# A change to a kernel

A Trainium2 kernel in raw Bass. Each change is traced through the code before it is run; then its result is given, and at the end why.

## The inputs

The reference program's inputs, by name, type and shape:

~~~text
x: float32 [4096, 128]
adj: float32 [4096, 4096]
L0_gnn_W: float32 [128, 128]
L0_gnn_b: float32 [128]
L1_gnn_gat_W: float32 [3, 128, 128]
L1_gnn_gat_a: float32 [3, 256, 1]
L1_gnn_edge_Wih: float32 [384, 128]
L1_gnn_edge_Whh: float32 [384, 128]
L1_gnn_edge_bih: float32 [384]
L1_gnn_edge_bhh: float32 [384]
L1_gnn_node_Wih: float32 [384, 128]
L1_gnn_node_Whh: float32 [384, 128]
L1_gnn_node_bih: float32 [384]
L1_gnn_node_bhh: float32 [384]
L2_gnn_W: float32 [128, 128]
L2_gnn_bias: float32 [128]
L2_gnn_b: float32 [1]
L3_gnn_evals: float32 [4096]
L3_gnn_t: float32 [1]
~~~

## The kernel

This version passes the check below. Parts that the changes do not touch are left out, as marked.

~~~python
from contextlib import ExitStack, contextmanager
import concourse.bass as bass
from concourse import mybir
ALU = mybir.AluOpType
ACT = mybir.ActivationFunctionType
F32 = mybir.dt.float32
BF16 = mybir.dt.bfloat16
I32 = mybir.dt.int32
AX_X = mybir.AxisListType.X
P = 128
N = 4096
D = 128
NT = N // P
HEADS = 3
RING = 4
LN_EPS = 1e-5
ALPHA = 0.2
BIG = float(2.0**100)
CH = 1024
# ... lines 20 to 29 left out
def wait_from(eng, sem, value):
    if not isinstance(value, int) or value > 0:
        eng.wait_ge(sem, value)
class Chain:
    def __init__(self, eng, sem):
        self.eng, self.sem, self.n = eng, sem, 0
# ... lines 36 to 39 left out
def build(nc, t_in, out, stop=99, force_signed=True):
    with ExitStack() as ctx:
        def sb(name, shape, dt=F32, c=ctx):
            return c.enter_context(nc.sbuf_tensor(name, shape, dt))
        live = []
        def sem(name):
            live.append(nc.alloc_semaphore(name=name))
            return live[-1]
# ... lines 48 to 51 left out
        ps = ctx.enter_context(nc.psum_tensor("banks", [P, 8, 512], F32))
        ident = sb("ident", [P, P])
        identb = sb("identb", [P, P], BF16)
        offdiag = sb("offdiag", [P, P])
        negdiag = sb("negdiag", [P, P])
# ... lines 57 to 73 left out
        def inverse_sqrt(dve, link, v, sq_in, sq_out, to_act, from_act):
# ... lines 75 to 77 left out
            link(nc.vector.tensor_tensor(tmp, sq_out, sq_out, ALU.mult))
            link(nc.vector.tensor_tensor(tmp, tmp, v, ALU.mult))
            link(nc.vector.tensor_scalar(tmp, tmp, -0.5, 1.5, ALU.mult, ALU.add))
            link(nc.vector.tensor_tensor(v, tmp, sq_out, ALU.mult))
        def norm_dve(dve, link, y, to_act, from_act):
# ... lines 83 to 86 left out
            link(nc.vector.tensor_scalar(rstd[:, :], mean[:, 1, :], LN_EPS, None, ALU.add))
            inverse_sqrt(dve, link, rstd[:, :], vc(4), vc(5), to_act, from_act)
            for t in range(NT):
                last = nc.vector.tensor_scalar(y[:, t * P:(t + 1) * P], y[:, t * P:(t + 1) * P],
                                               moments[:, 2 * t:2 * t + 1], rstd[:, t:t + 1],
                                               ALU.subtract, ALU.mult)
# ... lines 93 to 113 left out
        with ExitStack() as c01:
# ... lines 115 to 119 left out
            with ExitStack() as c0:
# ... lines 121 to 123 left out
                s_id0, s_id, s_w, s_x = sem("id_memset"), sem("id_ready"), sem("w0_in"), sem("x_in")
# ... lines 125 to 128 left out
                with nc.Block() as block:
                    @block.sync
                    def _(sp):
# ... lines 132 to 137 left out
                        sp.dma_start(x[:, :].rearrange("p (t c) -> p t c", c=P), x_node).then_inc(s_x, 16)
                        def load(t, u, r):
                            wait_from(sp, s_rowused, t - RING + 1)
                            sp.dma_start(ring[u][:, :], adj[bass.ts(t, P), :]).then_inc(s_row[u], 16)
                        tiles(sp, load, RING)
                    @block.gpsimd
                    def _(pool):
                        nc.gpsimd.memset(ident[:, :], 0.0).then_inc(s_id0, 1)
                        nc.gpsimd.memset(identb[:, :], 0.0).then_inc(s_id0, 1)
                        nc.gpsimd.memset(offdiag[:, :], 1.0).then_inc(s_id0, 1)
                        nc.gpsimd.memset(negdiag[:, :], 0.0).then_inc(s_id0, 1)
                        pool.wait_ge(s_id0, 4)
                        for m, fill in ((ident, 1.0), (identb, 1.0), (offdiag, 0.0), (negdiag, -BIG)):
# ... lines 151 to 153 left out
                    def _(pe):
                        pe.wait_ge(s_id, 4)
                        pe.wait_ge(s_x, 16)
# ... lines 157 to 181 left out
                    def _(dve):
                        dve.wait_ge(s_w, 96)
                        for q in range(NT // 4):
                            dve.wait_ge(s_h, q + 1)
                            nc.vector.tensor_tensor(
# ... lines 187 to 189 left out
                                ALU.add).then_inc(s_hev, 1)
                        def row_sum(t, u, r):
                            dve.wait_ge(s_row[u], r * 16 + 16)
                            nc.vector.tensor_reduce(rowsum[:, bass.ds(t, 1)], ring[u][:, :], AX_X,
                                                    ALU.add).then_inc(s_rowused, 1)
# ... lines 195 to 198 left out
                        link(nc.vector.tensor_scalar(rinv[:, :], rowsum[:, :], 1.0, None, ALU.add))
                        link(nc.vector.tensor_scalar(vc(0), rinv[:, :], 0.0, None, ALU.is_equal))
                        link(nc.vector.tensor_tensor(rinv[:, :], rinv[:, :], vc(0), ALU.add))
                        inverse_sqrt(dve, link, rinv[:, :], vc(4), vc(5), s_ta, s_fa)
                        link(nc.vector.tensor_scalar(vc(0), vc(0), -1.0, 1.0, ALU.mult, ALU.add))
                        link(nc.vector.tensor_tensor(rinv[:, :], rinv[:, :], vc(0), ALU.mult))
                        for t in range(NT):
                            last = nc.vector.tensor_scalar(g[:, t * P:(t + 1) * P], g[:, t * P:(t + 1) * P],
                                                           rinv[:, t:t + 1], None, ALU.mult)
# ... lines 208 to 211 left out
            with nc.Block() as block:
# ... lines 213 to 236 left out
                def _(dve):
                    tmp = col[:, 0:P]
                    def residual(t, u, r):
                        dve.wait_ge(s_agg, t + 1)
                        nc.vector.tensor_tensor(tmp, ps[:, u % 2, 0:D], g[:, bass.ts(t, P)],
                                                ALU.add).then_inc(s_ev, 1)
                        dve.wait_ge(s_ev, t + 1)
                        nc.vector.scalar_tensor_tensor(out=x[:, bass.ts(t, P)], in0=tmp, scalar=rinv[:, bass.ds(t, 1)],
                                                       in1=x[:, bass.ts(t, P)], op0=ALU.mult,
                                                       op1=ALU.add).then_inc(s_c, 1)
                        dve.wait_ge(s_c, t + 1)
                        nc.vector.bn_stats(stats[:, bass.ts(t, 6)], x[:, bass.ts(t, P)]).then_inc(s_c2, 1)
# ... lines 249 to 260 left out
        def gru(src, x, base, dst, wih, whh, bias, scale, own, steps, first_act=None, after_dve=None, sync=None):
# ... lines 262 to 290 left out
            def on_act(act):
                def body(q):
# ... lines 293 to 297 left out
                    nc.scalar.activation(rz3, pre3[:, :, 0:256], ACT.Tanh, scale=0.5).then_inc(s_rz, 1)
# ... lines 299 to 305 left out
            def on_dve(dve):
                def body(q):
                    dve.wait_ge(s_gate, q + 1)
                    nc.vector.tensor_tensor(pre3, ps[:, 2:6, :],
                                            bias[:, :].rearrange("p (a c) -> p a c", a=1).broadcast_to([P, 4, 512]),
                                            ALU.add).then_inc(s_pre, 1)
# ... lines 312 to 318 left out
                    link(nc.vector.tensor_scalar(rz[:, :], rz[:, :], 0.5, 0.5, ALU.mult, ALU.add))
                    link(nc.vector.tensor_tensor(cand3, rz3[:, :, 0:P], pre3[:, :, 384:512], ALU.mult))
                    nc.vector.tensor_tensor(cand3, cand3, pre3[:, :, 256:384], ALU.add).then_inc(s_nin, 1)
                    dve.wait_ge(s_n, q + 1)
                    x4 = x[:, bass.ts(q, 512)].rearrange("p (k c) -> p k c", c=P)
                    link(nc.vector.tensor_tensor(diff3, x4, cand3, ALU.subtract))
                    link(nc.vector.tensor_tensor(diff3, diff3, rz3[:, :, P:256], ALU.mult))
                    link(nc.vector.tensor_tensor(diff3, diff3, cand3, ALU.add))
                    for k in range(4):
                        t = q * 4 + k
                        last = nc.vector.scalar_tensor_tensor(
                            out=dst[:, bass.ts(t, P)], in0=diff[:, k * P:(k + 1) * P], scalar=scale[:, bass.ds(t, 1)],
                            in1=base[:, bass.ts(t, P)], op0=ALU.mult, op1=ALU.add)
                    link(last)
                    if after_dve is not None:
                        for k in range(4):
                            last = nc.vector.bn_stats(stats[:, bass.ts(q * 4 + k, 6)], dst[:, bass.ts(q * 4 + k, P)])
# ... lines 336 to 346 left out
        def gru_bias(dve, link, braw, bias):
            link(nc.vector.tensor_tensor(bias[:, 0:256], braw[:, 0:256], braw[:, 384:640], ALU.add))
            link(nc.vector.tensor_copy(bias[:, 256:384], braw[:, 256:384]))
            link(nc.vector.tensor_copy(bias[:, 384:512], braw[:, 640:768]))
        UC = 2 * HEADS * PARTS + 1
        UW = UC + 1
        with ExitStack() as c1:
# ... lines 354 to 357 left out
            with ExitStack() as ca:
# ... lines 359 to 421 left out
                with ExitStack() as cl:
# ... lines 423 to 428 left out
                    s_dz, s_pos, s_neg, s_ns, s_pn, s_rd = [sem(f"sums_{k}") for k in (
                        "diag_cleared", "positive", "negative", "ns_psum", "pn_psum", "read")]
                    with nc.Block() as block:
# ... lines 432 to 439 left out
                        def _(dve):
                            def masks(t, u, r):
                                dve.wait_ge(s_blk[u], r * 16 + 16)
                                d = ring[u][:, bass.ts(t, P)]
                                nc.vector.tensor_tensor(d, d, offdiag[:, :], ALU.mult).then_inc(s_dz, 1)
                                dve.wait_ge(s_dz, t + 1)
# ... lines 446 to 452 left out
                        def _(pe):
                            def sums(t, u, r):
                                pe.wait_ge(s_blk[u], r * 16 + 16)
                                pe.wait_ge(s_dz, t + 1)
# ... lines 457 to 461 left out
                                for m, (mask, ready) in enumerate(((pos[u], s_pos), (neg[u], s_neg))):
                                    pe.wait_ge(ready, t + 1)
                                    for j in range(NT):
                                        last = nc.tensor.matmul(ps[:, 2 + u, m * UC:(m + 1) * UC],
                                                                mask[:, j * P:(j + 1) * P],
# ... lines 467 to 471 left out
                        def _(act):
                            def keep(t, u, r):
                                act.wait_ge(s_ns, t + 1)
                                nc.scalar.copy(ns[:, bass.ts(t, P)], ps[:, u, 0:D])
                                act.wait_ge(s_pn, t + 1)
                                nc.scalar.copy(raw[:, bass.ts(t, 2 * UC)], ps[:, 2 + u, 0:2 * UC]).then_inc(s_rd, 1)
# ... lines 478 to 486 left out
                    with nc.Block() as block:
                        @block.vector
                        def _(dve):
# ... lines 490 to 494 left out
                            for m in range(2):
                                link(nc.vector.tensor_tensor(s4[:, :, m, :], r4[:, :, m, 12:18], r4[:, :, m, 6:12], ALU.add))
                                link(nc.vector.tensor_tensor(s4[:, :, m, :], s4[:, :, m, :], r4[:, :, m, 0:6], ALU.add))
                            e4 = esc[:, :].rearrange("p (s h t) -> p s h t", s=2, h=HEADS)
                            for h in range(HEADS):
                                for s in range(2):
                                    link(nc.vector.tensor_tensor(e4[:, s, h, :], s4[:, :, s, 2 * h],
                                                                 s4[:, :, 1 - s, 2 * h + 1], ALU.add))
                            link(nc.vector.tensor_scalar(sm[:, 0:192], esc[:, :], ALPHA, None, ALU.mult))
# ... lines 504 to 519 left out
                        def _(pe):
# ... lines 521 to 527 left out
                            for q in range(NT // 4):
                                if q >= 2:
                                    pe.wait_ge(s_pe_, q - 1)
                                for k in range(4):
                                    t = 4 * q + k
                                    last = nc.tensor.transpose(
                                        ps[:, q % 2, :].bitcast(BF16)[:, k * P:(k + 1) * P], pcol[:, t * P:(t + 1) * P],
                                        identb[:, :])
# ... lines 536 to 550 left out
                with ExitStack() as cg:
                    own = gru_buffers(cg, "edge")
                    wih, whh = sb("edge_wih", [P, 384], c=cg), sb("edge_whh", [P, 384], c=cg)
                    braw, bias = sb("edge_braw", [P, 768], c=cg), sb("edge_bias", [P, 512], c=cg)
                    s_in, s_b, s_fin, s_dn = sem("edge_in"), sem("edge_bias_ready"), sem("edge_done"), sem("edge_out")
                    pe_f, act_f, dve_f = gru(ns, x, x, ns, wih, whh, bias, diag, own, "edge")
                    with nc.Block() as block:
# ... lines 558 to 563 left out
                            sp.dma_start(edge_dram, ns[:, :]).then_inc(s_dn, 16)
                            sp.wait_ge(s_dn, 16)
                        @block.tensor
                        def _(pe):
                            pe.wait_ge(s_in, 48)
                            pe_f(pe)
                        @block.scalar
                        def _(act):
                            act_f(act)
                        @block.vector
                        def _(dve):
                            dve.wait_ge(s_in, 48)
                            gru_bias(dve, Chain(dve, s_b), braw, bias)
                            dve_f(dve)
                            nc.vector.tensor_copy(col[:, 0:1], diag[:, 0:1]).then_inc(s_fin, 1)
            if stop == 2:
                with ExitStack() as cd:
                    x = sb("dbg", [P, N], c=cd)
                    with nc.Block() as block:
                        @block.sync
                        def _(sp):
                            d = sem("dbg_in")
                            sp.dma_start(x[:, :], edge_dram).then_inc(d, 16)
                            sp.wait_ge(d, 16)
                            store_x(sp, x)
                return
            @contextmanager
            def only_if_signed(eng, signed):
                found = eng.alloc_register(f"negative_weights_{int(signed)}")
                eng.load(found, flag[0:1, 0:1])
                with eng.If_eq(found, int(signed)):
                    yield
            SLOTS, EXPD, WGT = 6, 3, 2
            with ExitStack() as cl:
                ebc = sb("ebc", [P, HEADS * N], c=cl)
                blk = [sb(f"at{i}", [P, N], c=cl) for i in range(2)]
                row = sb("row", [P, N], c=cl)
                score = sb("score", [P, SLOTS * CH], c=cl)
# ... lines 602 to 607 stand in the diff
                nrem = sb("nrem", [P, HEADS], c=cl)
                mx = sb("mx", [P, HEADS * NCH], c=cl)
                den = sb("den", [P, HEADS * NT * NCH], c=cl)
                iden = sb("iden", [P, HEADS], c=cl)
                es = [sb(f"es{i}", [P, D], c=cl) for i in range(2)]
                s_ebc, s_row, s_mask, s_top, s_top1, s_nm, s_den = [sem(f"gat_{k}") for k in (
# ... lines 614 to 622 stand in the diff
                    for t in range(start, 2):
                        body(t, t, 2)
                    with eng.Fori(1, NT // 2 - 1) as r:
                        body(r * 2, 0, 2)
                        body(r * 2 + 1, 1, 2)
                    body(NT - 2, 0, 1)
                    body(NT - 1, 1, 0)
                with nc.Block() as block:
                    @block.sync
                    def _(sp):
                        with only_if_signed(sp, False):
                            for h in range(HEADS):
                                sp.dma_start(ebc[:, h * N:(h + 1) * N],
                                             e_dram[h:h + 1, :].broadcast_to([P, N])).then_inc(s_ebc, 16)
                            def rows(t):
                                for c in range(NCH):
                                    wait_from(sp, s_top, t * Q - NCH + c + 1)
                                    sp.dma_start(row[:, c * CH:(c + 1) * CH],
                                                 adj[bass.ts(t, P), c * CH:(c + 1) * CH]).then_inc(s_row, 16)
                            def store(t, u):
                                sp.wait_ge(s_es, t + 1)
                                sp.dma_start(sup_dram[:, bass.ts(t, P)], es[u][:, :]).then_inc(s_eout[u], 16)
                            rows(0)
                            for u in range(2):
                                sp.dma_start(blk[u][:, :], adjT[u]).then_inc(s_blk[u], 16)
                            rows(1)
                            rows(2)
                            def load(t, u, left):
                                if left:
                                    rows(t + 1)
                                sp.wait_ge(s_b, (t - 1) * Q)
                                sp.dma_start(blk[u][:, :], adjT[t]).then_inc(s_blk[u], 16)
                                store(t - 2, u)
                            blocks(sp, load, start=2)
                            for u in range(2):
                                store(NT - 2 + u, u)
                            for u in range(2):
                                sp.wait_ge(s_eout[u], 16 * NT // 2)
                    @block.vector
                    def _(dve):
                        with only_if_signed(dve, False):
                            def row_mask(t):
                                dve.wait_ge(s_row, (t + 1) * 16 * NCH)
                                nc.vector.tensor_scalar(row[:, :], row[:, :], 0.0, -BIG, ALU.is_equal,
                                                        ALU.mult).then_inc(s_mask, 1)
                                dve.wait_ge(s_mask, t * 2 + 1)
                                d = row[:, bass.ts(t, P)]
                                nc.vector.tensor_tensor(d, d, negdiag[:, :], ALU.add).then_inc(s_mask, 1)
                            def row_piece(t, u, k):
                                h, c = k // NCH, k % NCH
                                slot = k % SLOTS
                                nc.vector.tensor_tensor_reduce(score[:, slot * CH:(slot + 1) * CH],
                                                               row[:, c * CH:(c + 1) * CH],
                                                               ebc[:, h * N + c * CH:h * N + (c + 1) * CH], 1.0, -3.0e38,
                                                               ALU.add, ALU.max, mx[:, k:k + 1]).then_inc(s_top, 1)
                                if c < NCH - 1:
                                    return
                                dve.wait_ge(s_top, t * Q + k + 1)
                                nc.vector.tensor_reduce(nrem[:, h:h + 1], mx[:, h * NCH:(h + 1) * NCH], AX_X,
                                                        ALU.max).then_inc(s_top1, 1)
                                dve.wait_ge(s_top1, t * HEADS + h + 1)
                                nc.vector.tensor_scalar(nmax[u][:, h:h + 1], nrem[:, h:h + 1], -BIG / 2, -1.0, ALU.max,
                                                        ALU.mult).then_inc(s_nm, 1)
                            def slot_free(t, k):
                                wait_from(dve, s_den, t * Q + k + 1 - SLOTS)
                            def max_parts(t, u):
                                dve.wait_ge(s_nm, (t + 1) * HEADS)
                                wait_from(dve, s_mtr, t)
                                src = nmax[u]
                                n = 0
                                for k in range(PARTS):
                                    s0 = PARTS + k
                                    part = mcol[:, s0:s0 + 2 * (P + KROWS) + 1:P + KROWS]
                                    ins = nc.vector.tensor_copy(part, src[:, :])
                                    if k == PARTS - 1:
                                        ins.then_inc(s_mcol, 1)
                                        break
                                    n += 1
                                    ins.then_inc(s_part, 1)
                                    dve.wait_ge(s_part, t * 4 + n)
                                    n += 1
# ... lines 704 to 719 stand in the diff
                                                        ALU.mult).then_inc(s_b, 1)
                            def combine(t, u):
                                dve.wait_ge(s_den, (t + 1) * Q)
                                wait_from(dve, s_es, t)
                                nc.vector.tensor_reduce(iden[:, :], den[:, bass.ds(t * Q, Q)]
                                                        .rearrange("p (h c) -> p h c", c=NCH), AX_X,
                                                        ALU.add).then_inc(s_e, 1)
                                dve.wait_ge(s_e, t * 5 + 1)
                                nc.vector.tensor_scalar(iden[:, :], iden[:, :], 1e-30, float(HEADS),
                                                        ALU.max, ALU.mult).then_inc(s_e, 1)
                                dve.wait_ge(s_e, t * 5 + 2)
                                nc.vector.reciprocal(iden[:, :], iden[:, :]).then_inc(s_e, 1)
                                dve.wait_ge(s_e, t * 5 + 3)
                                dve.wait_ge(s_num, (t + 1) * Q)
                                if not (isinstance(t, int) and t < 2):
                                    dve.wait_ge(s_eout[u], (t - u) * 8)
                                for h in range(HEADS):
                                    a = ps[:, 4 + u, h * D:(h + 1) * D]
                                    if h == 0:
                                        ins = nc.vector.tensor_scalar(es[u][:, :], a, iden[:, 0:1], None, ALU.mult)
                                    else:
                                        ins = nc.vector.scalar_tensor_tensor(out=es[u][:, :], in0=a,
                                                                             scalar=iden[:, h:h + 1], in1=es[u][:, :],
                                                                             op0=ALU.mult, op1=ALU.add)
                                    if h < HEADS - 1:
                                        ins.then_inc(s_e, 1)
# ... lines 746 to 753 stand in the diff
                                    last = nc.vector.memset(mcol[:, at:at + 1], 1.0)
                            last.then_inc(s_init, 1)
                            dve.wait_ge(s_init, 1)
                            dve.wait_ge(s_ebc, 16 * HEADS)
                            for t in range(2):
                                row_mask(t)
                                dve.wait_ge(s_mask, t * 2 + 2)
                                for k in range(Q):
# ... lines 762 to 768 stand in the diff
                                    for k in pieces:
                                        slot_free(t + 2, k)
                                    if q == 1 and left == 2:
                                        dve.wait_ge(s_mask, (t + 2) * 2 + 2)
                                    weigh(t, u, q)
                                    if q == 0 and not (isinstance(t, int) and t == 0):
                                        combine(t - 1, 1 - u)
                                    if q == 0 and left == 2:
                                        row_mask(t + 2)
# ... lines 778 to 784 stand in the diff
                                    combine(t, u)
                            blocks(dve, body)
                    @block.tensor
                    def _(pe):
                        with only_if_signed(pe, False):
                            def exponents(t, u, q):
# ... lines 791 to 801 stand in the diff
                                        j = c * TPC + b * 4 + k
                                        last = nc.tensor.matmul(ps[:, bank, k * P:(k + 1) * P], prow[:, j * P:(j + 1) * P],
                                                                mrow[u][:, h * P:(h + 1) * P], start=False, stop=True,
                                                                skip_group_check=True)
                                last.then_inc(s_x, 1)
                            def weighted_sum(t, u, q):
                                h, c = q // NCH, q % NCH
                                pe.wait_ge(s_b, t * Q + q + 1)
                                if q == 0:
                                    wait_from(pe, s_es, t - 1)
                                for k in range(TPC):
                                    j = c * TPC + k
                                    last = nc.tensor.matmul(ps[:, 4 + u, h * D:(h + 1) * D],
                                                            wgt[q % WGT][:, k * P:(k + 1) * P],
                                                            hW[:, (j * HEADS + h) * D:(j * HEADS + h + 1) * D],
                                                            start=(j == 0), stop=(j == NT - 1))
                                last.then_inc(s_num, 1)
                            def turn_max(t):
                                pe.wait_ge(s_mcol, t + 1)
                                wait_from(pe, s_mrow, t)
                                for h in range(HEADS):
                                    last = nc.tensor.transpose(ps[:, 6, :].bitcast(BF16)[:, h * P:(h + 1) * P],
                                                               mcol[:, h * P:(h + 1) * P], identb[:, :])
                                last.then_inc(s_mtr, 1)
                            pe.wait_ge(s_init, 1)
                            turn_max(0)
                            exponents(0, 0, 0)
                            exponents(0, 0, 1)
                            def body(t, u, left):
                                for q in range(Q):
                                    if q + 2 < Q:
                                        exponents(t, u, q + 2)
                                    elif left:
                                        exponents(t + 1, 1 - u, q + 2 - Q)
                                    weighted_sum(t, u, q)
                                    if q == 3 and left:
                                        turn_max(t + 1)
                            blocks(pe, body)
                    @block.scalar
                    def _(act):
                        with only_if_signed(act, False):
                            def row_sum(t, u, k):
                                slot = k % SLOTS
                                act.wait_ge(s_nm, t * HEADS + k // NCH + 1)
# ... lines 846 to 851 stand in the diff
                            def body(t, u, left):
                                for q in range(Q):
                                    act.wait_ge(s_x, t * Q + q + 1)
                                    wait_from(act, s_b, t * Q + q + 1 - EXPD)
                                    nc.scalar.activation(expd[q % EXPD][:, :], ps[:, 2 * (q % 2):2 * (q % 2) + 2, :]
                                                         .rearrange("p a c -> p (a c)"), ACT.Exp).then_inc(s_r, 1)
                                    if q < NCH:
                                        if left and not (isinstance(t, int) and t == 0):
                                            row_sum(t + 1, 1 - u, q + Q - NCH)
                                    elif left == 2:
# ... lines 862 to 872 stand in the diff
                    "blk", "row", "p_row", "q_row", "score", "wgt")]
                dcol = sb("signed_dcol", [P, HEADS * NT], c=cl)
                ones = sb("signed_ones", [P, P], c=cl)
                mdiag = sb("signed_mdiag", [P, P], c=cl)
                nmax, den, iden = [sb(f"signed_{k}", [P, 1], c=cl) for k in ("nmax", "den", "iden")]
                es = sb("signed_es", [P, D], c=cl)
                s_adj, s_sc, s_v0, s_v, s_nm, s_dg, s_mb, s_den, s_w, s_ex, s_wt, s_num, s_es, s_out = [
                    sem(f"signed_{k}") for k in (
                        "adj_in", "scores_in", "constants", "steps", "negmax", "max_diag", "max_row",
                        "den", "exponent", "expd", "weighted", "summed", "es", "es_out")]
                PER = 2 + 13 * HEADS - 1
                def each_tile(eng, body, after=None):
                    with only_if_signed(eng, True):
                        body(0)
                        with eng.Fori(1, NT) as t:
                            body(t)
                        if after is not None:
                            after()
                with nc.Block() as block:
                    @block.sync
                    def _(sp):
                        def load(t):
                            wait_from(sp, s_wt, t * HEADS)
                            sp.dma_start(row[:, :], adj[bass.ts(t, P), :]).then_inc(s_adj, 16)
                            sp.dma_start(blk[:, :], adjT[t]).then_inc(s_adj, 16)
                            for h in range(HEADS):
                                wait_from(sp, s_w, t * HEADS + h)
                                sp.dma_start(pb[:, :], e_dram[h:h + 1, :].broadcast_to([P, N])).then_inc(s_sc, 16)
                                sp.dma_start(qb[:, :], e_dram[HEADS + h:HEADS + h + 1, :]
                                             .broadcast_to([P, N])).then_inc(s_sc, 16)
                        each_tile(sp, load)
                    @block.tensor
                    def _(pe):
                        def body(t):
                            for h in range(HEADS):
                                pe.wait_ge(s_dg, t * HEADS + h + 1)
                                nc.tensor.matmul(ps[:, 0, 0:P], ones[:, :], mdiag[:, :], start=True,
# ... lines 910 to 918 left out
                    def _(act):
                        def body(t):
                            for h in range(HEADS):
                                act.wait_ge(s_nm, t * HEADS + h + 1)
                                nc.scalar.activation(wgt[:, :], score[:, :], ACT.Exp, bias=nmax[:, 0:1],
# ... lines 924 to 927 left out
                            act.dma_start(sup_dram[:, bass.ts(t, P)], es[:, :]).then_inc(s_out, 16)
                        each_tile(act, body, lambda: act.wait_ge(s_out, NT * 16))
                    @block.vector
                    def _(dve):
                        def body(t):
# ... lines 933 to 938 left out
                            for m in (row, blk):
                                d = m[:, bass.ts(t, P)]
                                link(nc.vector.tensor_tensor(d, d, offdiag[:, :], ALU.mult))
                            s3, b3 = [m[:, :].rearrange("p (j i) -> p j i", i=P) for m in (score, blk)]
                            for h in range(HEADS):
                                dve.wait_ge(s_sc, (t * HEADS + h) * 32 + 32)
                                link(nc.vector.tensor_tensor(pb[:, :], pb[:, :], qb[:, :], ALU.subtract))
                                link(nc.vector.scalar_tensor_tensor(out=score[:, :], in0=row[:, :], scalar=0.0,
                                                                    in1=pb[:, :], op0=ALU.is_gt, op1=ALU.mult))
                                link(nc.vector.tensor_tensor(score[:, :], score[:, :], qb[:, :], ALU.add))
                                link(nc.vector.tensor_scalar(qb[:, :], row[:, :], 0.0, -BIG, ALU.is_equal, ALU.mult))
                                link(nc.vector.tensor_tensor(score[:, :], score[:, :], qb[:, :], ALU.add))
                                link(nc.vector.tensor_reduce(nmax[:, :], score[:, :], AX_X, ALU.max))
                                nc.vector.tensor_scalar(nmax[:, :], nmax[:, :], -BIG / 2, -1.0, ALU.max,
                                                        ALU.mult).then_inc(s_nm, 1)
                                dve.wait_ge(s_nm, t * HEADS + h + 1)
                                nc.vector.tensor_scalar(mdiag[:, :], ident[:, :], nmax[:, 0:1], None,
                                                        ALU.mult).then_inc(s_dg, 1)
# ... lines 957 to 959 left out
                                link(nc.vector.scalar_tensor_tensor(out=s3, in0=b3, scalar=0.0,
                                                                    in1=dj.broadcast_to([P, NT, P]), op0=ALU.is_gt,
                                                                    op1=ALU.mult))
                                link(nc.vector.tensor_tensor(s3, s3, qj.broadcast_to([P, NT, P]), ALU.add))
                                dve.wait_ge(s_mb, t * HEADS + h + 1)
                                link(nc.vector.tensor_tensor(s3, s3, ps[:, 0, 0:P].rearrange("p (a i) -> p a i", a=1)
                                                             .broadcast_to([P, NT, P]), ALU.add))
                                link(nc.vector.tensor_scalar(qb[:, :], blk[:, :], 0.0, -BIG, ALU.is_equal, ALU.mult))
                                nc.vector.tensor_tensor(score[:, :], score[:, :], qb[:, :], ALU.add).then_inc(s_w, 1)
                                dve.wait_ge(s_ex, t * HEADS + h + 1)
                                nc.vector.tensor_tensor(wgt[:, :], score[:, :], blk[:, :], ALU.mult).then_inc(s_wt, 1)
                                link(nc.vector.tensor_scalar(iden[:, :], den[:, :], 1e-30, float(HEADS), ALU.max,
                                                             ALU.mult))
                                link(nc.vector.reciprocal(iden[:, :], iden[:, :]))
                                dve.wait_ge(s_num, t * HEADS + h + 1)
                                if h == 0:
                                    wait_from(dve, s_out, t * 16)
                                    link(nc.vector.tensor_scalar(es[:, :], ps[:, 1, 0:D], iden[:, 0:1], None, ALU.mult))
                                    continue
                                ins = nc.vector.scalar_tensor_tensor(out=es[:, :], in0=ps[:, 1, 0:D],
                                                                     scalar=iden[:, 0:1], in1=es[:, :],
                                                                     op0=ALU.mult, op1=ALU.add)
# ... lines 982 to 991 left out
        with ExitStack() as c2:
            x = sb("x2", [P, N], c=c2)
            with ExitStack() as cg:
# ... lines 995 to 997 left out
                braw, bias = sb("node_braw", [P, 768], c=cg), sb("node_bias", [P, 512], c=cg)
                s_in, s_b, s_n, s_ta, s_fa = [sem(f"node_{k}") for k in ("in", "bias_ready", "norm", "root_in", "root_out")]
                pe_f, act_f, dve_f = gru(es, x1, edge, x, wih, whh, bias, diag, own, "node",
                                         after_dve=lambda dve: norm_dve(dve, Chain(dve, s_n), x, s_ta, s_fa))
                with nc.Block() as block:
# ... lines 1003 to 1019 left out
                    def _(dve):
                        dve.wait_ge(s_in, 96)
                        gru_bias(dve, Chain(dve, s_b), braw, bias)
# ... lines 1023 to 1030 left out
            with ExitStack() as cl:
# ... lines 1032 to 1037 left out
                blk = [sb(f"blk2_{i}", [P, N], c=cl) for i in range(RING)]
                tnh = [sb(f"tnh{i}", [P, CH], c=cl) for i in range(2)]
                expd = [sb(f"expd2_{i}", [P, CH], c=cl) for i in range(2)]
# ... lines 1041 to 1044 left out
                with nc.Block() as block:
# ... lines 1046 to 1051 left out
                    def _(dve):
                        link = Chain(dve, s_c)
                        for t in range(NT):
                            last = nc.vector.tensor_tensor_reduce(agg[:, t * P:(t + 1) * P], x[:, t * P:(t + 1) * P],
                                                                  x[:, t * P:(t + 1) * P], 1.0, 0.0, ALU.mult, ALU.add,
# ... lines 1057 to 1059 left out
                        for t in range(NT):
                            last = nc.vector.tensor_scalar(agg[:, t * P:(t + 1) * P], x[:, t * P:(t + 1) * P],
                                                           rstd[:, t:t + 1], None, ALU.mult)
# ... lines 1063 to 1066 left out
                        link(nc.vector.tensor_scalar(bs[:, :], bval[:, :], 0.125, None, ALU.mult))
# ... lines 1068 to 1076 left out
                s_x, s_t, s_r, s_b, s_num, s_d, s_ag = [sem(f"cos_{k}") for k in (
                    "cosine", "tanh", "expd", "weighted", "summed", "recip", "agg")]
# ... lines 1079 to 1087 left out
                with nc.Block() as block:
                    @block.sync
                    def _(sp):
                        def load(t, u, last):
                            wait_from(sp, s_b, (t - RING + 1) * Q)
                            sp.dma_start(blk[u][:, :], adjT[t]).then_inc(s_blk[u], 16)
                        cos_tiles(sp, load)
                    @block.tensor
                    def _(pe):
                        def cosines(t, u, q):
                            wait_from(pe, s_t, t * Q + q - 1)
                            for k in range(TPC):
                                j = q * TPC + k
                                last = nc.tensor.matmul(ps[:, 2 * (q % 2) + k // 4, (k % 4) * P:(k % 4 + 1) * P],
                                                        xhT[:, j * P:(j + 1) * P], xhT[:, bass.ts(t, P)],
                                                        start=True, stop=True)
                            last.then_inc(s_x, 1)
# ... lines 1105 to 1124 left out
                    def _(act):
                        def tanh(t, q):
                            act.wait_ge(s_x, t * Q + q + 1)
                            wait_from(act, s_r, t * Q + q - 1)
                            nc.scalar.activation(tnh[q % 2][:, :], ps[:, 2 * (q % 2):2 * (q % 2) + 2, :]
                                                 .rearrange("p a c -> p (a c)"), ACT.Tanh,
                                                 scale=bs[:, 0:1]).then_inc(s_t, 1)
                        tanh(0, 0)
                        def body(t, u, last):
                            for q in range(Q):
# ... lines 1135 to 1140 left out
                                nc.scalar.activation(expd[q % 2][:, :], tnh[q % 2][:, :], ACT.Exp,
                                                     scale=8.0).then_inc(s_r, 1)
                        cos_tiles(act, body)
                    @block.vector
                    def _(dve):
                        def finish(t, u):
# ... lines 1147 to 1149 left out
                            nc.vector.tensor_scalar(agg[:, bass.ts(t, P)], ps[:, 4 + u % 2, 0:D], rec[:, 0:1], None,
                                                    ALU.mult).then_inc(s_ag, 1)
                        def body(t, u, last):
                            for q in range(Q):
# ... lines 1154 to 1157 left out
                                nc.vector.tensor_tensor(wgt[q % 2][:, :], expd[q % 2][:, :],
                                                        blk[u][:, q * CH:(q + 1) * CH], ALU.mult).then_inc(s_b, 1)
# ... lines 1160 to 1166 left out
                with nc.Block() as block:
# ... lines 1168 to 1184 left out
                    def _(dve):
                        for q in range(NT // 4):
                            dve.wait_ge(s_l, q + 1)
                            y4 = x[:, q * 512:(q + 1) * 512]
                            nc.vector.tensor_tensor(y4, y4, ps[:, 2 + q % 2, :], ALU.add).then_inc(s_y, 1)
                            dve.wait_ge(s_y, 2 * q + 1)
                            nc.vector.tensor_tensor(y4.rearrange("p (k c) -> p k c", c=D),
                                                    y4.rearrange("p (k c) -> p k c", c=D),
                                                    b2b[:, :].rearrange("p (a c) -> p a c", a=1).broadcast_to([P, 4, D]),
                                                    ALU.add).then_inc(s_y, 1)
# ... lines 1195 to 1208 left out
            with ExitStack() as cl:
# ... lines 1210 to 1214 left out
                for half in range(2):
                    src, operand = (adjC, x) if half == 0 else (adjT, spec)
                    s_blk = [sem(f"heat{half}_blk_in{i}") for i in range(RING)]
                    s_sum, s_ev, s_st = [sem(f"heat{half}_{k}") for k in ("summed", "read", "stats")]
                    s_n, s_ta, s_fa, s_done = [sem(f"heat{half}_{k}") for k in ("norm", "root_in", "root_out", "done")]
                    with nc.Block() as block:
# ... lines 1221 to 1241 left out
                        def _(act):
                            if half == 0:
                                act.wait_ge(s_co, 1)
                                nc.scalar.activation(coef[:, :], coef[:, :], ACT.Exp, scale=-1.0).then_inc(s_coef, 1)
# ... lines 1246 to 1248 left out
                        def _(dve):
                            if half == 0:
                                link = Chain(dve, s_c)
                                link(nc.vector.tensor_scalar(teff[:, :], tval[:, :], 1e-8, None, ALU.max))
                                nc.vector.tensor_scalar(coef[:, :], evals[:, :], teff[:, 0:1], None,
                                                        ALU.mult).then_inc(s_co, 1)
                                dve.wait_ge(s_coef, 1)
                                def scale(t, u, r):
                                    dve.wait_ge(s_sum, t + 1)
                                    nc.vector.tensor_scalar(spec[:, bass.ts(t, P)], ps[:, u % 2, 0:D],
                                                            coef[:, bass.ds(t, 1)], None, ALU.mult).then_inc(s_ev, 1)
                                tiles(dve, scale, RING)
                            else:
                                def residual(t, u, r):
                                    dve.wait_ge(s_sum, t + 1)
                                    xt = x[:, bass.ts(t, P)]
                                    nc.vector.tensor_tensor(xt, xt, ps[:, u % 2, 0:D], ALU.add).then_inc(s_ev, 1)
                                    dve.wait_ge(s_ev, t + 1)
                                    nc.vector.bn_stats(stats[:, bass.ts(t, 6)], xt).then_inc(s_st, 1)
# ... lines 1268 to 1271 left out
def layouts(inp):
    import numpy as np
    adj = np.ascontiguousarray(inp["adj"])
    blk = adj.reshape(NT, P, NT, P)
    f = np.ascontiguousarray
    return {
        "x": f(inp["x"]),
        "adj": adj,
        "adjT_blk": f(blk.transpose(0, 3, 2, 1)).reshape(NT, P, N),
        "adj_cols": f(blk.transpose(2, 1, 0, 3)).reshape(NT, P, N),
# ... lines 1282 to 1315 left out
~~~

## The check

Each version is built for the chip and then run in the instruction-level simulator with its race detector on. The run must end, and the outputs must be finite and agree with the reference within bounds. A version can fail by a data race, a semaphore race, a deadlock, NaN or inf, wrong values, a read of memory that it has not written, or a refusal by the build. The simulator fills memory that was never written with NaN and refuses most reads of bytes that still belong to an earlier tile.

## Change 1, to the kernel above

~~~diff
--- before.py
+++ after.py
@@ -602,6 +602,7 @@
                 maskT = [sb(f"maskT{i}", [P, N], BF16, c=cl) for i in range(2)]
                 expd = [sb(f"expd{i}", [P, CH], c=cl) for i in range(EXPD)]
                 wgt = [sb(f"wgt{i}", [P, CH], c=cl) for i in range(WGT)]
+                nbig = sb("minus_big_identity", [P, P], BF16, c=cl)
                 mcol = sb("mcol", [P, HEADS * P], BF16, c=cl)
                 mrow = [sb(f"mrow{i}", [P, HEADS * P], BF16, c=cl) for i in range(2)]
                 nmax = [sb(f"nmax{i}", [P, HEADS], c=cl) for i in range(2)]
@@ -614,9 +615,10 @@
                     "ebc_in", "row_in", "mask_steps", "max", "head_max", "negmax", "den")]
                 s_blk = [sem(f"gat_blk_in{i}") for i in range(2)]
                 s_part, s_mcol, s_mtr, s_mrow, s_lt, s_x, s_r, s_b, s_num = [sem(f"gat_{k}") for k in (
-                    "part_steps", "mcol", "mcol_T", "mrow", "maskT", "exponent", "expd", "weighted", "summed")]
+                    "part_steps", "mcol", "mcol_T", "mrow", "mask", "exponent", "expd", "weighted", "summed")]
                 s_e, s_es = sem("gat_es_steps"), sem("gat_es")
                 s_eout = [sem(f"gat_es_out{i}") for i in range(2)]
+                s_dz = sem("gat_diag_cleared")
                 s_id2, s_init = sem("gat_init"), sem("gat_mcol_init")
                 Q = HEADS * NCH
                 def blocks(eng, body, start=0):
@@ -704,16 +706,14 @@
                                     nc.vector.tensor_tensor(nrem[:, :], src[:, :], part, ALU.subtract).then_inc(s_part, 1)
                                     dve.wait_ge(s_part, t * 4 + n)
                                     src = nrem
-                            def block_mask(t, u, r16):
+                            def clear_diagonal(t, u, r16):
                                 dve.wait_ge(s_blk[u], r16)
-                                wait_from(dve, s_x, (t - 1) * Q)
-                                nc.vector.tensor_scalar(maskT[u][:, :], blk[u][:, :], 0.0, -BIG, ALU.is_equal,
-                                                        ALU.mult).then_inc(s_lt, 1)
-                                dve.wait_ge(s_lt, t * 2 + 1)
-                                d = maskT[u][:, bass.ts(t, P)]
-                                nc.vector.tensor_tensor(d, d, negdiag[:, :], ALU.add).then_inc(s_lt, 1)
+                                d = blk[u][:, bass.ts(t, P)]
+                                nc.vector.tensor_tensor(d, d, offdiag[:, :], ALU.mult).then_inc(s_dz, 1)
                             def weigh(t, u, q):
                                 c = q % NCH
+                                if q == 0:
+                                    dve.wait_ge(s_dz, t + 1)
                                 dve.wait_ge(s_r, t * Q + q + 1)
                                 wait_from(dve, s_num, t * Q + q + 1 - WGT)
                                 nc.vector.tensor_tensor(wgt[q % WGT][:, :], expd[q % EXPD][:, :], blk[u][:, c * CH:(c + 1) * CH],
@@ -746,8 +746,9 @@
                                         dve.wait_ge(s_e, t * 5 + 4 + h)
                                     else:
                                         ins.then_inc(s_es, 1)
+                            nc.vector.tensor_scalar(nbig[:, :], identb[:, :], -BIG, None, ALU.mult).then_inc(s_id2, 1)
                             nc.vector.memset(mcol[:, :], 0.0).then_inc(s_id2, 1)
-                            dve.wait_ge(s_id2, 1)
+                            dve.wait_ge(s_id2, 2)
                             for h in range(HEADS):
                                 for k in range(PARTS):
                                     at = h * P + h * KROWS + k
@@ -762,7 +763,7 @@
                                     slot_free(t, k)
                                     row_piece(t, t, k)
                                 max_parts(t, t)
-                            block_mask(0, 0, 16)
+                            clear_diagonal(0, 0, 16)
                             def body(t, u, left):
                                 for q in range(Q):
                                     pieces = {0: [], 1: [0], 2: [1, 2]}.get(q, [q]) if left == 2 else []
@@ -778,7 +779,7 @@
                                     for k in pieces:
                                         row_piece(t + 2, u, k)
                                     if q == 6 and left:
-                                        block_mask(t + 1, 1 - u, (t + 1 - (1 - u)) * 8 + 16)
+                                        clear_diagonal(t + 1, 1 - u, (t + 1 - (1 - u)) * 8 + 16)
                                     if q == Q - 1 and left == 2:
                                         max_parts(t + 2, u)
                                 if not left:
@@ -791,11 +792,11 @@
                                 h, c = q // NCH, q % NCH
                                 wait_from(pe, s_r, t * Q + q - 1)
                                 if q == 0:
-                                    pe.wait_ge(s_lt, (t + 1) * 2)
+                                    pe.wait_ge(s_lt, t + 1)
                                     pe.wait_ge(s_mrow, t + 1)
                                 for b in range(CH // 512):
                                     bank = 2 * (q % 2) + b
-                                    nc.tensor.matmul(ps[:, bank, :], identb[:, :],
+                                    nc.tensor.matmul(ps[:, bank, :], nbig[:, :],
                                                      maskT[u][:, c * CH + b * 512:c * CH + (b + 1) * 512],
                                                      start=True, stop=False, skip_group_check=True)
                                     for k in range(4):
@@ -846,6 +847,11 @@
                                 piece = score[:, slot * CH:(slot + 1) * CH]
                                 nc.scalar.activation(piece, piece, ACT.Exp, bias=nmax[u][:, k // NCH:k // NCH + 1],
                                                      accum_out=den[:, bass.ds(t * Q + k, 1)]).then_inc(s_den, 1)
+                            def block_mask(t, u):
+                                act.wait_ge(s_dz, t + 1)
+                                wait_from(act, s_x, (t - 1) * Q)
+                                nc.scalar.activation(maskT[u][:, :], blk[u][:, :], ACT.Relu, scale=-2.0**126,
+                                                     bias=1.0).then_inc(s_lt, 1)
                             def max_row(t, u):
                                 act.wait_ge(s_mtr, t + 1)
                                 nc.scalar.copy(mrow[u][:, :], ps[:, 6, :].bitcast(BF16)[:, 0:HEADS * P]).then_inc(s_mrow, 1)
@@ -862,11 +868,14 @@
                                         row_sum(t + 2, u, q - NCH)
                                     if q == 4 and left:
                                         max_row(t + 1, 1 - u)
+                                    if q == 7 and left:
+                                        block_mask(t + 1, 1 - u)
                             for t in range(2):
                                 for k in range(Q):
                                     row_sum(t, t, k)
                                 if t == 0:
                                     max_row(0, 0)
+                                    block_mask(0, 0)
                             blocks(act, body)
             with ExitStack() as cl:
                 blk, row, pb, qb, score, wgt = [sb(f"signed_{k}", [P, N], c=cl) for k in (
~~~

### Trace

1. The diff, hunk by hunk.
- Hunk 1: new SBUF tensor `nbig`, [128,128] bf16, 256 bytes per partition.
- Hunk 2: `s_lt` is renamed "mask"; new semaphore `s_dz`.
- Hunk 3: DVE `block_mask` becomes `clear_diagonal`, which writes `blk[u]` in place and increments `s_dz`; `weigh` waits `s_dz` at q == 0.
- Hunks 4 to 6: DVE writes `nbig`, the `s_id2` wait goes 1 to 2; both call sites are renamed.
- Hunk 7: PE waits `s_lt >= t + 1`; the stationary operand is `nbig`; banks 0 to 3.
- Hunks 8, 9: ACT `block_mask` reads `blk[u]`, writes `maskT[u]`, increments `s_lt`; called in the prologue and at q == 7.

2. Constants. CH = 1024 gives NCH = 4, Q = 12, TPC = 8; WGT = 2, EXPD = 3. The load of `adjT[t]` brings `s_blk[u]` to (t − u)·8 + 16: t = 0 gives 16, t = 1 gives 16, t = 2 gives 32, t = 31 gives 256. The unchanged argument agrees.

3. `nbig`. Who writes it before PE reads it? DVE's `tensor_scalar` increments `s_id2`, the `mcol` memset increments it again, `dve.wait_ge(s_id2, 2)` needs both, then the later memsets raise `s_init`, and `pe.wait_ge(s_init, 1)` precedes `exponents(0, 0, 0)`. The value −2^100 fits the bf16 exponent range; off-diagonal entries are −0. Both matmul operands are bf16 in SBUF. That wait chain orders the read.

4. `s_dz` and `s_lt` counts. `clear_diagonal` runs for t = 0 in the prologue and t + 1 at q == 6 while `left`, so for tiles 0 to 31: tile t raises `s_dz` to t + 1. ACT `block_mask` likewise runs once per tile, so `s_lt` = t + 1. Each semaphore has one producing engine; the Trainium skill, "PSUM — Partial Sum Buffer", states that ScalarE and VectorE queues are strict FIFO. The waits match for t = 0 (1), t = 15 (16), t = 31 (32). The earlier `s_dz` belongs to a finished block and carries another name.

5. DVE write into `blk[u]`. It follows `dve.wait_ge(s_blk[u], r16)`, so the load has landed. Readers of the diagonal: `weigh` waits `s_dz >= t + 1` at q == 0, ACT waits `act.wait_ge(s_dz, t + 1)`. Earlier readers of `blk[u]` (tile t − 2) must precede the load, which is the next step.

6. The reload of `blk[u]` against the new ACT reader. The load of tile t waits only `sp.wait_ge(s_b, (t - 1) * Q)`, meaning all `weigh(t − 2, ·)` are complete. Does that cover ACT's `block_mask(t − 2)`? `weigh(t−2, 0)` waits `s_r >= (t−2)·12 + 1`; that Exp waits `s_x >= (t−2)·12 + 1`; `exponents(t−2, u, 0)` waits `s_lt >= t − 1`, raised on completion of `block_mask(t − 2)`. For t = 2: `s_b` 12, `s_r` 1, `s_x` 1, `s_lt` 1. For t = 31: `s_b` 360, `s_r` 349, `s_lt` 30. Every link is a completion increment on an engine instruction, so the chain holds.

7. The write of `maskT[u]` against PE. The removed DVE block carried `wait_from(dve, s_x, (t - 1) * Q)`; ACT now has the same wait. For tile 2, `s_x >= 12` means all exponents of tile 0 are done; for tile 31, `s_x >= 360` covers tile 29. Tiles 0 and 1 give −12 and 0, skipped as Python ints, first writes. Inside `Fori`, t + 1 runs from 3 to 30, so the value is positive. The removed `s_lt` self-wait guarded only the `negdiag` add, which is gone. Did DVE need the `s_x` wait for anything else? At that point it wrote only `maskT`.

8. Deadlock, prologue. ACT: `row_sum(0, ·)`, `max_row(0, 0)`, `block_mask(0, 0)`, then `row_sum(1, ·)`. `block_mask(0, 0)` needs `s_dz >= 1`. DVE issues `clear_diagonal(0, 0, 16)` only after the loop `for t in range(2)`, that is, after `row_piece(1, 1, k)` for all 12 k and `max_parts(1, 1)`. Each piece follows `slot_free(t, k)`, which waits `s_den >= t * Q + k + 1 - SLOTS`.

9. Running that by hand. After `row_sum(0, 0..11)`, `s_den` = 12, and ACT passes `max_row(0, 0)` (PE's `turn_max(0)` needs `s_mcol >= 1`, given by `max_parts(0, 0)`). ACT then blocks on `s_dz >= 1`. DVE at t = 1: the wait is `s_den >= 7 + k`. k = 0 to 5 need 7 to 12 and pass. k = 6 needs 13, which only `row_sum(1, 1, 0)` supplies, and that stands behind `block_mask(0, 0)` on ACT. DVE never reaches `clear_diagonal(0, 0, 16)`. ACT waits on DVE, DVE waits on ACT; PE stands at `s_lt >= 1`. No timing breaks this cycle. In the earlier version ACT had no wait between the two tiles on anything DVE issues after that loop.

10. Is this branch taken? It sits under `only_if_signed(eng, False)`, selected by `flag`. The lines that set `flag`, and any use of `force_signed`, are left out. The default `force_signed=True` suggests that the signed path could be the one that runs, in which case no changed instruction executes; the printed lines do not settle it.

11. Steady state, briefly. `block_mask(t+1)` at ACT q == 7 needs DVE q == 6 of tile t, which needs `s_r >= 12t + 7` (already issued), `s_num >= 12t + 5`, and `slot_free(t+2, 6)`: `s_den >= 12t + 25`, from `row_sum(t+2, 0)` at ACT q == 4. All come earlier than q == 7. PE needs `s_lt >= t + 2` at its q == 10. No cycle appears here.

12. Values. Relu(1 − 2^126·a) is 1 for a = 0 and 0 for a ≥ 2^-126; times −2^100 it reproduces the old mask, the diagonal included since it is cleared to 0. The product overflows only for a ≥ 4; the weight range is not printed. Clearing the diagonal in `weigh` multiplies an exp that was already 0. On an immediate bias of 1.0, the Trainium skill, "ScalarE: Activation LUTs", says scale and bias may be immediates.

13. Weighing. The semaphore counts, `nbig`, `maskT` and the `blk` reload are ordered. The prologue cycle of step 9 is certain on every schedule once the unsigned branch runs, and arises before any masked value is used. The one escape is the unprinted `flag` of step 10. The forecast is a deadlock at `act.wait_ge(s_dz, 1)` against `s_den >= 13`.

Verdict before the run: it deadlocks (chance of passing: 14 in 100).

### Result

The version deadlocked.

~~~text
DeadlockException: Deadlock detected!
simulate(): machine quiescent with 29 timeline(s) still parked — deadlock:
  core 0 I-2420: parked on SemWait { wait: SyncWait { sync_type: semaphore, id: 144, ant_name: Some("gat_max"), wait_mode: sem_ge_imm, wait_value: Some(21), wait_reg: None }, receive_overhead_ns: 0 }
  core 0 I-2649: parked on SemWait { wait: SyncWait { sync_type: semaphore, id: 147, ant_name: Some("gat_den"), wait_mode: sem_ge_imm, wait_value: Some(13), wait_reg: None }, receive_overhead_ns: 7 }
  core 0 I-3474: parked on SemWait { wait: SyncWait { sync_type: semaphore, id: 154, ant_name: Some("gat_mask"), wait_mode: sem_ge_imm, wait_value: Some(1), wait_reg: None }, receive_overhead_ns: 12 }
[cut]
~~~

## Trying a fix

Step 9 found this cycle: `gat_den` 13 is DVE's `slot_free(1, 6)`, `gat_mask` 1 is PE's, `gat_max` 21 is SP's `rows(2)`; ACT's wait falls in the cut. ACT must finish `row_sum(1, 1, k)` before `block_mask(0, 0)`; moving that call keeps DVE's order.

~~~diff
--- before.py
+++ after.py
@@ -876,5 +876,5 @@
                                 if t == 0:
                                     max_row(0, 0)
-                                    block_mask(0, 0)
+                            block_mask(0, 0)
                             blocks(act, body)
             with ExitStack() as cl:
~~~

ACT now supplies `s_den` up to 24 without waiting for `s_dz`, so DVE can finish both prologue tiles and clear the first diagonal. `block_mask(0, 0)` still precedes ACT's first `s_x` wait. No count or buffer changes, and the steady state of step 11 has no cycle. The remaining risk is what the deadlock hid: the value of the immediate bias, and edge weights of 4 or more, which overflow the product. Chance of passing: 88 in 100.

The patched version passed the check.

The run confirms that the deadlock is gone and that no second fault fails this check; the patched version was not run on a chip. The patch cures the fault. "ACT must finish `row_sum(1, 1, k)`" is too strong: the slot waits end at `s_den >= 18`, and DVE could instead raise `s_dz` before its k = 6 wait. Given up is the overlap of PE's first `exponents` with the last `row_sum(1, 1, k)` calls.

## Why change 1 failed

Each engine works through its own instructions in order, so an instruction behind an unmet wait on its engine is not issued. Before the change DVE's `block_mask(0, 0, 16)`, at the same place after the loop, fed only PE through `s_lt`, and ACT's prologue waited for nothing that DVE issued after the loop. A chip would hang too, since these waits cannot be met on any schedule (not run).

The trace in hindsight. The forecast was right, and steps 8 and 9 decided it; they hold. Step 10 rested on left-out lines, the setting of `flag`. Its guess that the signed path might run is settled by the result, since the parked waits belong to the unsigned branch. The patched version keeps the code of steps 3 to 7, 11 and 12, so the steady state, the immediate bias and the overflow doubt raised no failure in the simulator on the test's inputs. The trace named no second fault, and the passing run shows none.

To carry over. When a step is moved to another engine and gains a wait on a new semaphore, run the prologue of both engines by hand. Check that the increment waited for is not placed behind a wait that only later instructions of the waiting engine can meet.
